# Expert phase: token rows gathered further ahead, and the expert weight reload split into two stages

A Trainium2 kernel in raw Bass, reviewed for correctness before it was run.

## The reference

~~~python
import numpy as np
import jax
import jax.numpy as jnp
def _softmax(x, axis=-1):
    return jax.nn.softmax(x, axis=axis)
def _gelu(x):
    return jax.nn.gelu(x, approximate=True)
def _silu(x):
    return jax.nn.silu(x)
def _sigmoid(x):
    return jax.nn.sigmoid(x)
def _layernorm(x, axis=-1, eps=1e-05):
    m = jnp.mean(x, axis=axis, keepdims=True)
    v = jnp.var(x, axis=axis, keepdims=True)
    return (x - m) / jnp.sqrt(v + eps)
def _scatter_add(tgt, idx, src, axis=0):
    return tgt.at[idx].add(src)
def _segment_sum(src, seg, n):
    return jax.ops.segment_sum(src, seg, n)
kernel_name = 'mk_decoder_preln_d1_seqx_r4_204617'
def setup_inputs(seed: int=0):
    np.random.seed(seed)
    _w = jnp.asarray
    def _rec_inputs():
        import jax
        import jax.numpy as jnp
        _rk = jax.random.key(seed)
        x = -0.0003929 + 0.9999 * jax.random.normal(jax.random.fold_in(_rk, 1), (16, 256, 512), jnp.float32)
        _lenS = 256 - jax.random.randint(jax.random.fold_in(_rk, 7), (16,), 0, max(1, 256 // 4) + 1, jnp.int32)
        _lenS2 = 256 - jax.random.randint(jax.random.fold_in(_rk, 8), (16,), 0, max(1, 256 // 4) + 1, jnp.int32)
        _ctx_2048P = jax.random.normal(jax.random.fold_in(_rk, 11), (16, 16, 512), jnp.float32)
        _ctx_2048c = jax.random.dirichlet(jax.random.fold_in(_rk, 511), 0.3 * jnp.ones((16,), jnp.float32), (16, 256))
        _ctx_2048t = jnp.einsum('bsk,bkd->bsd', _ctx_2048c, _ctx_2048P)
        _ctx_2048t = _ctx_2048t * jax.lax.rsqrt(jnp.mean(jnp.square(_ctx_2048t)) + 1e-12) * 0.953939
        ctx_2048 = 2.81802e-05 + 1.00001 * (_ctx_2048t + 0.3 * jax.random.normal(jax.random.fold_in(_rk, 611), (16, 256, 512), jnp.float32))
        return (x, ctx_2048)
    x, ctx_2048 = _rec_inputs()
    def _L0_attn_setup():
        import jax, jax.numpy as jnp
        import numpy as np
        import math
        D = 512
        H = 16
        KV = 4
        DH = D // H
        REP = H // KV
        LAMBDA_INIT = 0.8 - 0.6 * math.exp(-0.3 * 0)
        ROPE_BASE = 10000.0
        EPS = 1e-05
        def _rope(x, cos, sin):
            x1, x2 = (x[..., ::2], x[..., 1::2])
            c = cos[None, None]
            s = sin[None, None]
            o1 = x1 * c - x2 * s
            o2 = x1 * s + x2 * c
            return jnp.stack([o1, o2], axis=-1).reshape(x.shape)
        def _forward(x, Wq, Wk, Wv, Wo, lambda_q1, lambda_k1, lambda_q2, lambda_k2, gn_w, gn_b):
            B, T, _ = x.shape
            q = (x @ Wq).reshape(B, T, H, 2 * DH).transpose(0, 2, 1, 3)
            k = (x @ Wk).reshape(B, T, KV, 2 * DH).transpose(0, 2, 1, 3)
            v = (x @ Wv).reshape(B, T, KV, 2 * DH).transpose(0, 2, 1, 3)
            q1, q2 = (q[..., :DH], q[..., DH:])
            k1, k2 = (k[..., :DH], k[..., DH:])
            inv = 1.0 / ROPE_BASE ** (jnp.arange(0, DH, 2, dtype=jnp.float32) / DH)
            freqs = jnp.arange(T, dtype=jnp.float32)[:, None] * inv[None, :]
            cos, sin = (jnp.cos(freqs), jnp.sin(freqs))
            q1, q2 = (_rope(q1, cos, sin), _rope(q2, cos, sin))
            k1, k2 = (_rope(k1, cos, sin), _rope(k2, cos, sin))
            k1 = jnp.repeat(k1, REP, axis=1)
            k2 = jnp.repeat(k2, REP, axis=1)
            v = jnp.repeat(v, REP, axis=1)
            mask = jnp.triu(jnp.full((T, T), -jnp.inf, dtype=x.dtype), k=1)[None, None]
            scale = 1.0 / math.sqrt(DH)
            s1 = jnp.einsum('bhtd,bhsd->bhts', q1, k1) * scale + mask
            s2 = jnp.einsum('bhtd,bhsd->bhts', q2, k2) * scale + mask
            a1 = jax.nn.softmax(s1, axis=-1)
            a2 = jax.nn.softmax(s2, axis=-1)
            lam = jnp.exp(jnp.sum(lambda_q1 * lambda_k1)) - jnp.exp(jnp.sum(lambda_q2 * lambda_k2)) + LAMBDA_INIT
            diff = a1 - lam * a2
            out = jnp.einsum('bhts,bhsd->bhtd', diff, v)
            out = out.transpose(0, 2, 1, 3)
            mean = jnp.mean(out, axis=(1, 3), keepdims=True)
            var = jnp.var(out, axis=(1, 3), keepdims=True)
            out = (out - mean) * jax.lax.rsqrt(var + EPS)
            out = out * gn_w.reshape(1, 1, H, 2 * DH) + gn_b.reshape(1, 1, H, 2 * DH)
            out = out.reshape(B, T, 2 * H * DH) * (1.0 - LAMBDA_INIT)
            return out @ Wo
        key = jax.random.key(seed)
        ks = jax.random.split(key, 12)
        B, T = (1, 512)
        s = 0.02
        return {'x': jax.random.normal(ks[0], (B, T, D), jnp.float32), 'Wq': jax.random.normal(ks[1], (D, 2 * H * DH), jnp.float32) * s, 'Wk': jax.random.normal(ks[2], (D, 2 * KV * DH), jnp.float32) * s, 'Wv': jax.random.normal(ks[3], (D, 2 * KV * DH), jnp.float32) * s, 'Wo': jax.random.normal(ks[4], (2 * H * DH, D), jnp.float32) * s, 'lambda_q1': jax.random.normal(ks[5], (DH,), jnp.float32) * 0.1, 'lambda_k1': jax.random.normal(ks[6], (DH,), jnp.float32) * 0.1, 'lambda_q2': jax.random.normal(ks[7], (DH,), jnp.float32) * 0.1, 'lambda_k2': jax.random.normal(ks[8], (DH,), jnp.float32) * 0.1, 'gn_w': jnp.ones((2 * H * DH,), jnp.float32), 'gn_b': jnp.zeros((2 * H * DH,), jnp.float32)}
    _L0_attn_all = _L0_attn_setup()
    _L0_attn_in = {k: v for k, v in _L0_attn_all.items() if k in ('Wq', 'Wk', 'Wv', 'Wo', 'lambda_q1', 'lambda_k1', 'lambda_q2', 'lambda_k2', 'gn_w', 'gn_b')}
    del _L0_attn_all
    def _L0_xattn_setup():
        import jax, jax.numpy as jnp
        import numpy as np
        N, D, L = (8, 256, 512)
        key = jax.random.key(seed)
        ks = jax.random.split(key, 5)
        s = 1.0 / np.sqrt(D)
        return {'X1': jax.random.normal(ks[0], (N, D, L), dtype=jnp.float32), 'X2': jax.random.normal(ks[1], (N, D, L), dtype=jnp.float32), 'QW': jax.random.normal(ks[2], (D, D), dtype=jnp.float32) * s, 'Qb': jnp.zeros((D,), dtype=jnp.float32), 'KW': jax.random.normal(ks[3], (D, D), dtype=jnp.float32) * s, 'Kb': jnp.zeros((D,), dtype=jnp.float32), 'VW': jax.random.normal(ks[4], (D, D), dtype=jnp.float32) * s, 'Vb': jnp.zeros((D,), dtype=jnp.float32)}
    _L0_xattn_all = _L0_xattn_setup()
    _L0_xattn_in = {k: v for k, v in _L0_xattn_all.items() if k in ('QW', 'Qb', 'KW', 'Kb', 'VW', 'Vb')}
    del _L0_xattn_all
    def _L0_ffn_setup():
        import jax, jax.numpy as jnp
        import numpy as np
        B, S, D = (1, 256, 512)
        E, K, F = (64, 8, 192)
        C = 64
        def _moe(x, router_w, w1, v1, w2):
            T = x.shape[0]
            logits = x @ router_w.T
            probs = jax.nn.softmax(logits, axis=-1)
            wts, idx = jax.lax.top_k(probs, K)
            wts = wts / jnp.sum(wts, axis=-1, keepdims=True)
            R = T * K
            e_flat = idx.reshape(-1)
            tok = jnp.arange(R) // K
            order = jnp.argsort(e_flat)
            e_s, tok_s = (e_flat[order], tok[order])
            w_s = wts.reshape(-1)[order]
            counts = jnp.bincount(e_flat, length=E)
            starts = jnp.cumsum(counts) - counts
            pos = jnp.arange(R) - starts[e_s]
            valid = pos < C
            pos_c = jnp.minimum(pos, C - 1)
            xg = jnp.zeros((E, C, D), x.dtype).at[e_s, pos_c].add(jnp.where(valid[:, None], x[tok_s], 0.0))
            h = jax.nn.silu(jnp.einsum('ecd,efd->ecf', xg, w1)) * jnp.einsum('ecd,efd->ecf', xg, v1)
            y = jnp.einsum('ecf,efd->ecd', h, w2)
            yr = y[e_s, pos_c] * jnp.where(valid, w_s, 0.0)[:, None]
            return jnp.zeros((T, D), x.dtype).at[tok_s].add(yr)
        key = jax.random.key(seed)
        k0, k1, k2, k3, k4 = jax.random.split(key, 5)
        return {'hidden_states': jax.random.normal(k0, (B, S, D), jnp.float32), 'router_w': jax.random.normal(k1, (E, D), jnp.float32) * 0.02, 'w1': jax.random.normal(k2, (E, F, D), jnp.float32) * 0.02, 'v1': jax.random.normal(k3, (E, F, D), jnp.float32) * 0.02, 'w2': jax.random.normal(k4, (E, F, D), jnp.float32) * 0.02}
    _L0_ffn_all = _L0_ffn_setup()
    _L0_ffn_in = {k: v for k, v in _L0_ffn_all.items() if k in ('router_w', 'w1', 'v1', 'w2')}
    del _L0_ffn_all
    return {'x': x, 'ctx_2048': ctx_2048, 'L0_attn_Wq': _L0_attn_in['Wq'], 'L0_attn_Wk': _L0_attn_in['Wk'], 'L0_attn_Wv': _L0_attn_in['Wv'], 'L0_attn_Wo': _L0_attn_in['Wo'], 'L0_attn_lambda_q1': _L0_attn_in['lambda_q1'], 'L0_attn_lambda_k1': _L0_attn_in['lambda_k1'], 'L0_attn_lambda_q2': _L0_attn_in['lambda_q2'], 'L0_attn_lambda_k2': _L0_attn_in['lambda_k2'], 'L0_attn_gn_w': _L0_attn_in['gn_w'], 'L0_attn_gn_b': _L0_attn_in['gn_b'], 'L0_xattn_QW': _L0_xattn_in['QW'], 'L0_xattn_Qb': _L0_xattn_in['Qb'], 'L0_xattn_KW': _L0_xattn_in['KW'], 'L0_xattn_Kb': _L0_xattn_in['Kb'], 'L0_xattn_VW': _L0_xattn_in['VW'], 'L0_xattn_Vb': _L0_xattn_in['Vb'], 'L0_ffn_router_w': _L0_ffn_in['router_w'], 'L0_ffn_w1': _L0_ffn_in['w1'], 'L0_ffn_v1': _L0_ffn_in['v1'], 'L0_ffn_w2': _L0_ffn_in['w2']}
def reference(x, ctx_2048, L0_attn_Wq, L0_attn_Wk, L0_attn_Wv, L0_attn_Wo, L0_attn_lambda_q1, L0_attn_lambda_k1, L0_attn_lambda_q2, L0_attn_lambda_k2, L0_attn_gn_w, L0_attn_gn_b, L0_xattn_QW, L0_xattn_Qb, L0_xattn_KW, L0_xattn_Kb, L0_xattn_VW, L0_xattn_Vb, L0_ffn_router_w, L0_ffn_w1, L0_ffn_v1, L0_ffn_w2):
    import jax
    import jax.numpy as jnp
    def _L0_attn_ref(x, Wq, Wk, Wv, Wo, lambda_q1, lambda_k1, lambda_q2, lambda_k2, gn_w, gn_b):
        import jax, jax.numpy as jnp
        import numpy as np
        import math
        D = 512
        H = 16
        KV = 4
        DH = D // H
        REP = H // KV
        LAMBDA_INIT = 0.8 - 0.6 * math.exp(-0.3 * 0)
        ROPE_BASE = 10000.0
        EPS = 1e-05
        def _rope(x, cos, sin):
            x1, x2 = (x[..., ::2], x[..., 1::2])
            c = cos[None, None]
            s = sin[None, None]
            o1 = x1 * c - x2 * s
            o2 = x1 * s + x2 * c
            return jnp.stack([o1, o2], axis=-1).reshape(x.shape)
        def _forward(x, Wq, Wk, Wv, Wo, lambda_q1, lambda_k1, lambda_q2, lambda_k2, gn_w, gn_b):
            B, T, _ = x.shape
            q = (x @ Wq).reshape(B, T, H, 2 * DH).transpose(0, 2, 1, 3)
            k = (x @ Wk).reshape(B, T, KV, 2 * DH).transpose(0, 2, 1, 3)
            v = (x @ Wv).reshape(B, T, KV, 2 * DH).transpose(0, 2, 1, 3)
            q1, q2 = (q[..., :DH], q[..., DH:])
            k1, k2 = (k[..., :DH], k[..., DH:])
            inv = 1.0 / ROPE_BASE ** (jnp.arange(0, DH, 2, dtype=jnp.float32) / DH)
            freqs = jnp.arange(T, dtype=jnp.float32)[:, None] * inv[None, :]
            cos, sin = (jnp.cos(freqs), jnp.sin(freqs))
            q1, q2 = (_rope(q1, cos, sin), _rope(q2, cos, sin))
            k1, k2 = (_rope(k1, cos, sin), _rope(k2, cos, sin))
            k1 = jnp.repeat(k1, REP, axis=1)
            k2 = jnp.repeat(k2, REP, axis=1)
            v = jnp.repeat(v, REP, axis=1)
            mask = jnp.triu(jnp.full((T, T), -jnp.inf, dtype=x.dtype), k=1)[None, None]
            scale = 1.0 / math.sqrt(DH)
            s1 = jnp.einsum('bhtd,bhsd->bhts', q1, k1) * scale + mask
            s2 = jnp.einsum('bhtd,bhsd->bhts', q2, k2) * scale + mask
            a1 = jax.nn.softmax(s1, axis=-1)
            a2 = jax.nn.softmax(s2, axis=-1)
            lam = jnp.exp(jnp.sum(lambda_q1 * lambda_k1)) - jnp.exp(jnp.sum(lambda_q2 * lambda_k2)) + LAMBDA_INIT
            diff = a1 - lam * a2
            out = jnp.einsum('bhts,bhsd->bhtd', diff, v)
            out = out.transpose(0, 2, 1, 3)
            mean = jnp.mean(out, axis=(1, 3), keepdims=True)
            var = jnp.var(out, axis=(1, 3), keepdims=True)
            out = (out - mean) * jax.lax.rsqrt(var + EPS)
            out = out * gn_w.reshape(1, 1, H, 2 * DH) + gn_b.reshape(1, 1, H, 2 * DH)
            out = out.reshape(B, T, 2 * H * DH) * (1.0 - LAMBDA_INIT)
            return out @ Wo
        return _forward(x, Wq, Wk, Wv, Wo, lambda_q1, lambda_k1, lambda_q2, lambda_k2, gn_w, gn_b)
    def _L0_xattn_ref(X1, X2, QW, Qb, KW, Kb, VW, Vb):
        import jax, jax.numpy as jnp
        import numpy as np
        N, D, L = (8, 256, 512)
        q = jnp.einsum('ndl,ed->nle', X1, QW) + Qb
        k = jnp.einsum('ndl,ed->nle', X2, KW) + Kb
        v = jnp.einsum('ndl,ed->nle', X2, VW) + Vb
        scores = jnp.einsum('nqd,nkd->nqk', q, k)
        attn = jax.nn.softmax(scores, axis=-1)
        H = jnp.einsum('nqk,nkd->nqd', attn, v)
        return jnp.swapaxes(H, -1, -2)
    def _L0_ffn_ref(hidden_states, router_w, w1, v1, w2):
        import jax, jax.numpy as jnp
        import numpy as np
        B, S, D = (1, 256, 512)
        E, K, F = (64, 8, 192)
        C = 64
        def _moe(x, router_w, w1, v1, w2):
            T = x.shape[0]
            logits = x @ router_w.T
            probs = jax.nn.softmax(logits, axis=-1)
            wts, idx = jax.lax.top_k(probs, K)
            wts = wts / jnp.sum(wts, axis=-1, keepdims=True)
            R = T * K
            e_flat = idx.reshape(-1)
            tok = jnp.arange(R) // K
            order = jnp.argsort(e_flat)
            e_s, tok_s = (e_flat[order], tok[order])
            w_s = wts.reshape(-1)[order]
            counts = jnp.bincount(e_flat, length=E)
            starts = jnp.cumsum(counts) - counts
            pos = jnp.arange(R) - starts[e_s]
            valid = pos < C
            pos_c = jnp.minimum(pos, C - 1)
            xg = jnp.zeros((E, C, D), x.dtype).at[e_s, pos_c].add(jnp.where(valid[:, None], x[tok_s], 0.0))
            h = jax.nn.silu(jnp.einsum('ecd,efd->ecf', xg, w1)) * jnp.einsum('ecd,efd->ecf', xg, v1)
            y = jnp.einsum('ecf,efd->ecd', h, w2)
            yr = y[e_s, pos_c] * jnp.where(valid, w_s, 0.0)[:, None]
            return jnp.zeros((T, D), x.dtype).at[tok_s].add(yr)
        b, s, d = hidden_states.shape
        x = hidden_states.transpose(1, 0, 2).reshape(s * b, d)
        out = _moe(x, router_w, w1, v1, w2)
        return out.reshape(s, b, d).transpose(1, 0, 2)
    x = x + _L0_attn_ref(_layernorm(x, axis=-1), L0_attn_Wq, L0_attn_Wk, L0_attn_Wv, L0_attn_Wo, L0_attn_lambda_q1, L0_attn_lambda_k1, L0_attn_lambda_q2, L0_attn_lambda_k2, L0_attn_gn_w, L0_attn_gn_b)
    x = x + _L0_xattn_ref(_layernorm(x, axis=-1), ctx_2048, L0_xattn_QW, L0_xattn_Qb, L0_xattn_KW, L0_xattn_Kb, L0_xattn_VW, L0_xattn_Vb)
    x = x + _L0_ffn_ref(_layernorm(x, axis=-1), L0_ffn_router_w, L0_ffn_w1, L0_ffn_v1, L0_ffn_w2)
    return x
_drawn_inputs = setup_inputs
def setup_inputs(seed=0):
    import zlib
    import numpy as np
    out = dict(_drawn_inputs(seed))
    spreads = {'L0_attn_gn_w': (1.0, 0.2),
     'L0_attn_gn_b': (0.0, 0.1),
     'L0_xattn_Qb': (0.0, 0.1),
     'L0_xattn_Kb': (0.0, 2.0),
     'L0_xattn_Vb': (0.0, 0.405)}
    factors = {'L0_attn_lambda_k1': 5.907,
     'L0_attn_lambda_q2': 8.0,
     'L0_attn_lambda_k2': 8.0,
     'L0_ffn_router_w': 8.0,
     'L0_ffn_w1': 8.0,
     'L0_ffn_v1': 8.0,
     'L0_ffn_w2': 8.0}
    for name, (base, spread) in spreads.items():
        noise = np.random.default_rng([zlib.crc32(name.encode()), seed]).standard_normal(out[name].shape)
        drawn = base * np.exp(spread * noise) if base else spread * noise
        out[name] = jnp.asarray(drawn.astype(out[name].dtype))
    for name, factor in factors.items():
        out[name] = (out[name] * factor).astype(out[name].dtype)
    return out
~~~

## The kernel before

This version passed the check below.

Parts that the change does not touch are left out, as marked.

~~~python
import math
from contextlib import ExitStack
import numpy as np
import concourse.bass as bass
from concourse import mybir
FP32 = mybir.dt.float32
BF16 = mybir.dt.bfloat16
I32 = mybir.dt.int32
ALU = mybir.AluOpType
ACT = mybir.ActivationFunctionType
AX = mybir.AxisListType
P = 128
B, T, D = 16, 256, 512
H, KV, DH = 16, 4, 32
TT = T // P
KC = D // P
HD = 2 * DH
UNITS = H // 2
NQK = 2 * H * DH + 2 * KV * DH
NQKV = NQK + KV * HD
ROPE_PARTS = [(0, 512), (512, 512), (1024, 256)]
BANK = 512
EXPERTS, TOPK, FF, CAP = 64, 8, 192, 64
TOKENS = B * T
ROW = D + EXPERTS
PAIRS = EXPERTS // 2
LAMBDA_INIT = 0.8 - 0.6 * math.exp(0.0)
EPS = 1e-5
SCALE = 1.0 / math.sqrt(DH)
MASKED = -1e30
STEPS = [0, 2, 30, 9, 9]
IDENT, TRI, HEADS, COS, SIN, KEY0, SPARE, TAB = 0, 128, 640, 768, 832, 896, 898, 962
GW, GB, QB, KB, VB, LAM, COLS = 0, 8, 16, 18, 20, 22, 150
# ... lines 34 to 67 left out
class Round:
    BANKS = ([0, 1, 2, 3], [4, 5], [6, 7])
# ... lines 70 to 91 left out
ROUNDS = all_rounds()
def build(nc, x, ctx, wqkv, wo, wx, wr, cols, tabs, w13, w2, out, table):
    with ExitStack() as stack:
        psum = stack.enter_context(nc.psum_tensor("psum", [P, 8, BANK], FP32))
        keys = stack.enter_context(nc.sbuf_tensor("keys", [P, B * P], FP32))
        tab = stack.enter_context(nc.sbuf_tensor("tab", [P, TAB], FP32))
        with ExitStack() as st:
            attention(nc, st, psum, x, ctx, wqkv, wo, wx, wr, cols, tabs, out, table, keys, tab)
        with ExitStack() as st:
            experts(nc, st, psum, w13, w2, out, table, keys, tab)
def alone(eng):
    eng.nop(nofuse=True)
def attention(nc, st, psum, x, ctx, wqkv, wo, wx, wr, cols, tabs, out, table, keys, tab):
    def sb(name, shape, dt=FP32):
        return st.enter_context(nc.sbuf_tensor(name, shape, dt))
    def sem(name):
        return st.enter_context(nc.semaphore(name))
# ... lines 109 to 171 left out
    def emptied(eng, ring, name):
        bank, turn = ring[name]
        eng.wait_ge(free[bank], turn + 1)
    def rounds(fori, body):
        for r in range(-1, 2):
            body(r, ROUNDS[r])
        with fori(2, B - 1) as r:
            body(r, ROUNDS["loop"])
        for r in range(B - 1, B + 2):
# ... lines 181 to 184 left out
    def _(sp):
        def rows_of(a, i):
            return a[bass.ds(i * T, T), :].rearrange("(t p) d -> p t d", p=P)
        sp.dma_start(tab[:, :], tabs).then_inc(loaded, 16)
        sp.dma_start(xt[:, :, :], rows_of(x, 0)).then_inc(x_in, 16)
        for dst, src in ((col[:, :], cols), (wqkv_sb[:, :, :], wqkv), (wx_sb[:, :, :, :], wx),
                         (wo_sb[:, :, :], wo), (wr_sb[:, :, :], wr)):
            sp.dma_start(dst, src).then_inc(loaded, 16)
        sp.dma_start(ct[:, :, :], rows_of(ctx, 0)).then_inc(ctx_in, 16)
        def body(r, rd, more=True):
            score, turns, sums = rd.at(r)
            if 3 in rd.stages:
                b = r - 1
                if not rd.first(3):
                    sp.wait_ge(out_done, 16 * b)
                    alone(sp)
                    sp.wait_ge(normed[1], 2 * TT * b)
                    alone(sp)
                sp.dma_start(x1[:, :, :], rows_of(x, b)).then_inc(x1_load, 16)
            if 1 in rd.stages and more:
                sp.wait_ge(normed[0], TT * (r + 2))
                alone(sp)
                sp.dma_start(xt[:, :, :], rows_of(x, r + 2)).then_inc(x_in, 16)
            if 3 in rd.stages and 2 in rd.stages:
                bank, turn = sums["vx1"]
                sp.wait_ge(full[bank], turn)
                alone(sp)
                sp.dma_start(ct[:, :, :], rows_of(ctx, r)).then_inc(ctx_in, 16)
            if 4 in rd.stages:
                sp.wait_ge(row_in, r - 1)
                alone(sp)
                sp.dma_start(rows_of(table, r - 2), row[:, :, :]).then_inc(row_done, 16)
            if 3 in rd.stages:
                emptied(sp, sums, "h1")
                alone(sp)
                sp.dma_start(rows_of(out, r - 1), x1[:, :, :]).then_inc(out_done, 16)
        for r in range(-1, 2):
            body(r, ROUNDS[r])
        with nc.sync.Fori(2, B - 2) as r:
            body(r, ROUNDS["loop"])
        body(B - 2, ROUNDS["loop"], more=False)
# ... lines 226 to 229 left out
    @block.gpsimd
    def _(pool):
        nc.gpsimd.memset(half[:, :], -0.5).then_inc(zeroed, 1)
        nc.gpsimd.memset(kz[:, :, :, :], 0.0).then_inc(zeroed, 1)
        pool.wait_ge(zeroed, 2)
        def body(r, rd):
            score, turns, sums = rd.at(r)
            s1, s2, s3 = (n in rd.stages for n in (1, 2, 3))
            def root(later, b, n):
                k, per = 2 * later + n, (2 * TT if later else TT)
                pool.wait_ge(stats[later], b * per + (n + 1))
                alone(pool)
                nc.gpsimd.tensor_scalar(ve[:, k:k + 1], mv[:, k, 1:2], EPS, None, ALU.add).then_inc(ve_in[later], 1)
                pool.wait_ge(ve_in[later], b * per + (n + 1))
                nc.gpsimd.tensor_tensor(rstd[:, k:k + 1], ve[:, k:k + 1], half[:, 0:1], ALU.pow).then_inc(rooted[later], 1)
            def rope(k):
                lo, n = ROPE_PARTS[k % 3]
                if k % 3 < 2:
                    emptied(pool, sums, ("qa", "qb")[k % 3] + str(k // 3))
                else:
                    pool.wait_ge(k_roped, (r + 1) * TT + (k // 3 + 1))
                nc.gpsimd.tensor_tensor(qk[:, k // 3, lo:lo + n], rope1[:, k % 2, 0:n], rope2[:, k % 2, 0:n],
                                        ALU.add).then_inc(rope_sum, 1)
            if s1:
# ... lines 254 to 264 left out
            if s2:
                emptied(pool, sums, "gvar")
                nc.gpsimd.tensor_tensor(grs[:, :], gve[:, :], half[:, :], ALU.pow).then_inc(groot, 1)
            if s1:
                emptied(pool, sums, "kv0")
                emptied(pool, sums, "kv1")
                if s2:
                    filled(pool, sums, f"pv{UNITS - 1}")
                alone(pool)
                nc.gpsimd.tensor_copy(v[:, :, :], v_next[:, :, :]).then_inc(v_in, 1)
        rounds(nc.gpsimd.Fori, body)
    @block.scalar
    def _(act):
# ... lines 278 to 280 left out
        def body(r, rd):
            score, turns, sums = rd.at(r)
            s1, s2, s3, s4 = (n in rd.stages for n in (1, 2, 3, 4))
            def exponentials(j):
                act.wait_ge(max_in, r * UNITS + (j + 1))
                for t in range(TT):
                    for q in range(4):
                        bank, _ = score[f"s{j}" + ("A" if t == 0 else "BC"[q // 2])]
                        lo, n = (q * P, P) if t == 0 else (q % 2 * T, T)
                        k = 4 * t + q
                        ins = nc.scalar.activation(ex[:, j % 2, q, t * P:t * P + n], psum[:, bank, lo:lo + n], ACT.Exp,
                                                   bias=nm[:, j % 2, k:k + 1], scale=SCALE,
                                                   accum_out=den[:, j % 2, k:k + 1])
# ... lines 294 to 304 left out
            def value(t):
                ps, freed = filled(act, sums, f"kv{t}")
                act.wait_ge(k_roped, (r + 1) * TT + (t + 1))
                nc.scalar.copy(v_next[:, t, :], ps[:, 256:512]).then_inc(freed, 1)
            def halves(ring, name, dst):
                ps, freed = filled(act, ring, name)
                nc.scalar.copy(dst, ps.rearrange("p (a b) -> p a b", a=dst.shape[1])).then_inc(freed, 1)
            def biased(name, n, bias):
                ps, freed = filled(act, sums, name)
                dst = kx if name[0] == "k" else qx
                nc.scalar.activation(dst[:, n, :], ps, ACT.Identity, bias=col[:, bias + n:bias + n + 1]).then_inc(freed, 1)
            unit(0)
            if s3:
# ... lines 318 to 362 left out
    def _(dve):
# ... lines 364 to 380 left out
        def body(r, rd):
# ... lines 382 to 385 left out
            def after(stage, ins):
                steps[stage] += 1
                ins.then_inc(step[stage], 1)
                dve.wait_ge(step[stage], batch[stage] * STEPS[stage] + steps[stage])
            def measure(later, n, src):
                k = 2 * later + n
                after(3 if later else 1, vec.bn_stats(st6[:, k, :], src))
                alone(dve)
                vec.bn_aggr(mv[:, k, :], st6[:, k, :]).then_inc(stats[later], 1)
            def normalise(later, n, src, dst):
                k, per = 2 * later + n, (2 * TT if later else TT)
                dve.wait_ge(rooted[later], batch[3 if later else 1] * per + (n + 1))
                vec.tensor_scalar(dst, src, mv[:, k, 0:1], rstd[:, k:k + 1], ALU.subtract, ALU.mult).then_inc(normed[later], 1)
            def halves(ring, name, dst):
                ps, freed = filled(dve, ring, name)
                vec.tensor_copy(dst, ps.rearrange("p (a b) -> p a b", a=dst.shape[1])).then_inc(freed, 1)
            def rope(k):
                t, part = divmod(k, 3)
# ... lines 404 to 407 left out
                g, h = n // DH, DH // 2
                src = ps[:, 0:n].rearrange("p (g d) -> p g d", d=DH)
                a = rope1[:, k % 2, 0:n].rearrange("p (g d) -> p g d", d=DH)
                b = rope2[:, k % 2, 0:n].rearrange("p (g d) -> p g d", d=DH)
                cos = tab[:, COS + t * DH:COS + (t + 1) * DH]
                sin = tab[:, SIN + t * DH:SIN + (t + 1) * DH]
                vec.tensor_tensor(b[:, :, 0:h], src[:, :, h:DH], sin[:, 0:h].unsqueeze(1).broadcast_to([P, g, h]), ALU.mult)
                vec.tensor_tensor(b[:, :, h:DH], src[:, :, 0:h], sin[:, h:DH].unsqueeze(1).broadcast_to([P, g, h]), ALU.mult)
                ins = vec.tensor_tensor(a, src, cos.unsqueeze(1).broadcast_to([P, g, DH]), ALU.mult)
                ins.then_inc(freed if part < 2 else k_roped, 1)
            def maxima(j):
# ... lines 419 to 469 left out
            def choose():
# ... lines 471 to 474 left out
                after(4, vec.tensor_scalar(prob[:, 1, :], pexp[:, 1, :], rr[:, 1:2], None, ALU.mult))
                alone(dve)
                vec.max(top[:, 0, :], prob[:, 0, :])
                after(4, vec.max(top[:, 1, :], prob[:, 1, :]))
# ... lines 479 to 546 left out
            def gap8():
                if s1:
                    rope(5)
                if s4:
                    ps, freed = filled(dve, turns, "keyT")
                    after(4, vec.tensor_scalar(keycol[:, :], keycol[:, :], -1.0, None, ALU.add))
                    alone(dve)
                    vec.tensor_copy(keys[:, bass.ds((r - 2) * P, P)], ps[:, 0:P]).then_inc(freed, 1)
                if s3:
                    for t in range(TT):
# ... lines 557 to 571 left out
            if s2:
                emptied(dve, sums, f"oT{UNITS - 1}")
                alone(dve)
                for j in range(UNITS):
                    ins = vec.bn_aggr(gmv[:, j, :], go6[:, j, :])
# ... lines 577 to 687 left out
            if s1:
                pe.wait_ge(normed[0], (r + 2) * TT)
                for n in range(2):
                    turn(f"xnT{n}", [xn[:, t, c * P:(c + 1) * P] for c in (2 * n, 2 * n + 1) for t in range(TT)])
            unit(3)
            if s1:
                emptied(pe, turns, "xnT0")
                emptied(pe, turns, "xnT1")
                qkv(0, 0)
            if s4:
                pe.wait_ge(normed[1], (r - 1) * (2 * TT))
                for n in range(2):
                    turn(f"rT{n}", [row[:, t, c * P:(c + 1) * P] for c in (2 * n, 2 * n + 1) for t in range(TT)])
            if s1:
                qkv(0, 1)
            unit(4)
            if s3:
                pe.wait_ge(normed[1], (r - 1) * (2 * TT) + TT)
                for n in range(2):
                    product(f"qx{n}", [[(wx_sb[:, 0, t, n * P:(n + 1) * P], xn2[:, t, :]) for t in range(TT)]])
                context_v(0)
            if s4:
                emptied(pe, turns, "rT0")
                emptied(pe, turns, "rT1")
                for t in range(TT):
                    product(f"route{t}", [[(rT[:, c, t * P:(t + 1) * P], wr_sb[:, c, :]) for c in range(KC)]], EXPERTS)
            unit(5)
            if s3:
                for name in ("kx0", "kx1", "qx0", "qx1"):
                    emptied(pe, sums, name)
                for q in range(4):
                    ps, done = begin(pe, score, f"x{q}")
                    mm(ps, qx[:, 0, q * P:(q + 1) * P], kx[:, 0, :], True, False)
                    mm(ps, qx[:, 1, q * P:(q + 1) * P], kx[:, 1, :], False, True).then_inc(done, 1)
            if s1:
                qkv(0, 2)
                qkv(1, 0)
            unit(6)
            if s3:
                context_v(1)
            unit(7)
            if s3:
                turn_weights(0)
                turn_weights(1)
            if s1:
                qkv(1, 1)
            if s3:
                turn_weights(2)
                turn_weights(3)
            unit(8)
            if s1:
                qkv(1, 2)
            if s4:
                pe.wait_ge(row_in, r - 1)
                turn("keyT", [keyed[:, :, :].rearrange("p a b -> p (a b)")])
            if s3:
                emptied(pe, turns, "pT2")
                emptied(pe, turns, "pT3")
                emptied(pe, sums, "vx0")
                emptied(pe, sums, "vx1")
                for n in range(2):
                    product(f"h{n}", [[(vx[:, k, n * P:(n + 1) * P], prT[:, k, :]) for k in range(4)]])
            unit(9)
            if s1:
                pe.wait_ge(rope_sum, (r + 2) * (3 * TT))
                turn("kT", [qk[:, t, (UNITS + g) * P:(UNITS + g + 1) * P] for g in range(2) for t in range(TT)])
                turn_queries(0)
            unit(10)
            if s1:
                for n in range(1, 4):
                    turn_queries(n)
            if s2:
                heads = tab[:, HEADS:HEADS + P]
                pe.wait_ge(gstat, r + 1)
                product("gmean", [[(heads, gmv[:, :, 0])]], UNITS)
                emptied(pe, sums, "gmean")
                product("gvar", [[(heads, gdev[:, :])]], UNITS)
            if s1:
                emptied(pe, turns, "qT2")
                emptied(pe, turns, "qT3")
            for ring in (score, turns, sums):
                ring.ended()
        rounds(nc.tensor.Fori, body)
    block_context.__exit__(None, None, None)
def experts(nc, st, psum, w13, w2, out, table, keys, tab):
    def sb(name, shape, dt=FP32):
        return st.enter_context(nc.sbuf_tensor(name, shape, dt))
    def sem(name):
        return st.enter_context(nc.semaphore(name))
    def pairs(fori, pair):
        for n in range(SLOTS):
            pair(n, 0, n)
        with fori(1, PAIRS // SLOTS - 1) as i:
            for n in range(SLOTS):
                pair(i * SLOTS + n, i, n)
        for n in range(SLOTS):
            pair(PAIRS - SLOTS + n, PAIRS // SLOTS - 1, n, SLOTS - n)
    SLOTS = 4
    w13_sb = [sb(f"w13_sb{n}", [P, 2, KC * 2 * FF]) for n in range(SLOTS)]
    w2a_sb = [sb(f"w2a_sb{n}", [P, 2, D]) for n in range(SLOTS)]
    w2b_sb = [sb(f"w2b_sb{n}", [FF - P, 2, D]) for n in range(SLOTS)]
    ident = tab[:, IDENT:IDENT + P]
    firsts = sb("firsts", [P, CAP])
    both = sb("both", [EXPERTS, 2 * CAP])
    slot = sb("slot", [EXPERTS, CAP])
    sloti, low, high = (sb(n, [EXPERTS, CAP], I32) for n in ("sloti", "low", "high"))
    held = sb("held", [EXPERTS, CAP])
    rowf = sb("rowf", [EXPERTS, 2, CAP])
    tmp, rows_to = sb("tmp", [EXPERTS, CAP]), sb("rows_to", [EXPERTS, CAP])
    from_idx = sb("from_idx", [P, PAIRS], I32)
    to_idx = sb("to_idx", [CAP, EXPERTS], I32)
    gidx = [sb(f"gidx{n}", [P, 1], I32) for n in range(SLOTS)]
    sidx = [sb(f"sidx{n}", [CAP, 1], I32) for n in range(2)]
    gx = [sb(f"gx{n}", [P, ROW]) for n in range(SLOTS)]
    wcol = [sb(f"wcol{n}", [P, 1]) for n in range(SLOTS)]
    gxT = [sb(f"gxT{n}", [P, KC, P]) for n in range(2)]
    eh = [sb(f"eh{n}", [P, FF]) for n in range(2)]
    sig, gate = ([sb(f"{name}{n}", [P, FF]) for n in range(2)] for name in ("sig", "gate"))
    g = [sb(f"g{n}", [P, FF]) for n in range(2)]
    gT = [sb(f"gT{n}", [P, 2, P]) for n in range(2)]
    y = [sb(f"y{n}", [P, D]) for n in range(SLOTS)]
    zeros = sb("zeros", [CAP, D])
    pick, joined = sem("pick"), sem("joined")
    picked_out, rows_in, index_in = sem("picked_out"), sem("rows_in"), sem("index_in")
    zero_in, zero_out = sem("zero_in"), sem("zero_out")
    w_in = [sem(f"w_in{n}") for n in range(SLOTS)]
    idx_in, sidx_in, added = sem("idx_in"), sem("sidx_in"), sem("added")
    gx_in = [sem(f"gx_in{n}") for n in range(SLOTS)]
    gx_turned, gxT_in, wcol_in = sem("gx_turned"), sem("gxT_in"), sem("wcol_in")
    hidden, eh_in, g_in, g_turned, gT_in, y_full, y_in = (
        sem(n) for n in ("hidden", "eh_in", "g_in", "g_turned", "gT_in", "y_full", "y_in"))
    moe_step = sem("moe_step")
    turn_ps = [psum[:, n, :] for n in range(2)]
    hidden_ps = [psum[:, 2 + n, 0:2 * FF] for n in range(2)]
    gate_ps = [psum[:, 4 + n, 0:2 * P] for n in range(2)]
    y_ps = [psum[:, 6 + n, :] for n in range(2)]
    with nc.Block() as block:
        @block.sync
        def _(sp):
            def weights(k, n):
                e = bass.ds(2 * k, 2)
                for dst, src in ((w13_sb[n][:, :, :], w13[e]), (w2a_sb[n][:, :, :], w2[e, 0:P, :]),
                                 (w2b_sb[n][:, :, :], w2[e, P:FF, :])):
                    sp.dma_start(dst, src.rearrange("h p f -> p h f")).then_inc(w_in[n], 16)
            for n in range(SLOTS):
                weights(n, n)
            sp.wait_ge(zero_in, 1)
            sp.dma_start(out[TOKENS:TOKENS + CAP, :], zeros[:, :]).then_inc(zero_out, 16)
            sp.wait_ge(pick, 8)
            sp.dma_start(both[:, 0:CAP], firsts[0:EXPERTS, :]).then_inc(joined, 16)
            sp.dma_start(both[:, CAP:2 * CAP], firsts[EXPERTS:P, :]).then_inc(joined, 16)
            with nc.sync.Fori(0, PAIRS // SLOTS - 1) as i:
                for n in range(SLOTS):
                    sp.wait_ge(y_full, i * SLOTS + (n + 1))
                    alone(sp)
                    weights(i * SLOTS + (SLOTS + n), n)
        @block.gpsimd
        def _(pool):
            nc.gpsimd.memset(zeros[:, :], 0.0).then_inc(zero_in, 1)
            pool.wait_ge(zero_out, 16)
            pool.wait_ge(index_in, 2)
            def fetch(k, n):
                nc.gpsimd.tensor_copy(gidx[n][:, :], from_idx[:, bass.ds(k, 1)]).then_inc(idx_in, 1)
                pool.wait_ge(idx_in, k + 1)
                alone(pool)
                nc.gpsimd.indirect_dma_start(
                    out=gx[n][:, :], out_offset=None, in_=table,
                    in_offset=bass.IndirectOffsetOnAxis(ap=gidx[n][:, 0:1], axis=0)).then_inc(gx_in[n], 16)
            def add(k, n, h, first):
                if not first or h:
                    pool.wait_ge(added, k * 32 + 16 * h)
                    alone(pool)
                nc.gpsimd.tensor_copy(sidx[h][:, :], to_idx[:, bass.ds(2 * k + h, 1)]).then_inc(sidx_in, 1)
                pool.wait_ge(sidx_in, 2 * k + (h + 1))
                alone(pool)
                nc.gpsimd.indirect_dma_start(
                    out=out, out_offset=bass.IndirectOffsetOnAxis(ap=sidx[h][:, 0:1], axis=0),
                    in_=y[n][h * CAP:(h + 1) * CAP, :], in_offset=None, compute_op=ALU.add).then_inc(added, 16)
            def pair(k, i, n, left=SLOTS):
                pool.wait_ge(y_in, k + 1)
                alone(pool)
                first = isinstance(k, int) and k == 0
                add(k, n, 0, first)
                if left > 3:
                    fetch(k + 3, (n + 3) % SLOTS)
                add(k, n, 1, first)
            for n in range(3):
                fetch(n, n)
            pairs(nc.gpsimd.Fori, pair)
            pool.wait_ge(added, PAIRS * 32)
        @block.scalar
        def _(act):
            def tokens(k, n):
                act.wait_ge(gx_turned, k + 1)
                nc.scalar.copy(gxT[n % 2][:, :, :], turn_ps[n % 2].rearrange("p (c s) -> p c s", c=KC)).then_inc(gxT_in, 1)
            def exponential(k, n):
                act.wait_ge(hidden, k + 1)
                nc.scalar.activation(eh[n % 2][:, :], hidden_ps[n % 2][:, 0:FF], ACT.Exp, scale=-1.0).then_inc(eh_in, 1)
            def gated(k, n):
                act.wait_ge(g_turned, k + 1)
                nc.scalar.copy(gT[n % 2][:, 0, :], gate_ps[n % 2][:, 0:P])
                nc.scalar.copy(gT[n % 2][0:FF - P, 1, :], gate_ps[n % 2][0:FF - P, P:2 * P]).then_inc(gT_in, 1)
            tokens(0, 0)
            exponential(0, 0)
            tokens(1, 1)
            def pair(k, i, n, left=SLOTS):
                if left > 1:
                    exponential(k + 1, n + 1)
                gated(k, n)
                if left > 2:
                    tokens(k + 2, n + 2)
            pairs(nc.scalar.Fori, pair)
        @block.vector
        def _(dve):
            vec = nc.vector
            rounds = CAP // 8
            def earliest(src, dst, call):
                for r in range(rounds):
                    vec.max(dst[:, 8 * r:8 * r + 8], src).then_inc(pick, 1)
                    dve.wait_ge(pick, call * rounds + r + 1)
                    if r < rounds - 1:
                        vec.match_replace(src, dst[:, 8 * r:8 * r + 8], src, 0.0).then_inc(picked_out, 1)
                        dve.wait_ge(picked_out, call * (rounds - 1) + r + 1)
            earliest(keys[:, :], firsts[:, :], 0)
            dve.wait_ge(joined, 32)
            earliest(both[:, :], slot[:, :], 1)
            done = [0]
            def then(ins):
                done[0] += 1
                ins.then_inc(rows_in, 1)
                dve.wait_ge(rows_in, done[0])
            then(vec.tensor_scalar(sloti[:, :], slot[:, :], -1.0, float(TOKENS), ALU.mult, ALU.add))
            then(vec.tensor_scalar(low[:, :], sloti[:, :], B - 1, 8, ALU.bitwise_and, ALU.logical_shift_left))
            then(vec.tensor_scalar(high[:, :], sloti[:, :], 4, T - 1, ALU.logical_shift_right, ALU.bitwise_and))
            then(vec.tensor_tensor(tmp[:, :], low[:, :], high[:, :], ALU.add))
            then(vec.tensor_scalar(held[:, :], slot[:, :], 0.5, None, ALU.is_gt))
            then(vec.tensor_tensor(rowf[:, 0, :], tmp[:, :], held[:, :], ALU.mult))
            then(vec.tensor_copy(rowf[:, 1, :], rowf[:, 0, :]))
            then(vec.tensor_tensor(tmp[:, :], tab[0:EXPERTS, SPARE:SPARE + CAP], held[:, :], ALU.mult))
            then(vec.tensor_tensor(tmp[:, :], tab[0:EXPERTS, SPARE:SPARE + CAP], tmp[:, :], ALU.subtract))
            then(vec.tensor_tensor(rows_to[:, :], tmp[:, :], rowf[:, 0, :], ALU.add))
            dve.wait_ge(index_in, 1)
            dup = turn_ps[0][:, 0:EXPERTS].rearrange("p (k e) -> p k e", e=2)
            vec.tensor_copy(from_idx[0:CAP, :], dup[0:CAP, :, 0])
            vec.tensor_copy(from_idx[CAP:P, :], dup[CAP:P, :, 1])
            vec.tensor_copy(to_idx[:, :], turn_ps[1][0:CAP, 0:EXPERTS]).then_inc(index_in, 1)
            def silu(k, i, n):
                m = n % SLOTS
                dve.wait_ge(gx_in[m], i * 16 + (n // SLOTS * 16 + 16))
                alone(dve)
                vec.tensor_copy(wcol[m][0:CAP, :], gx[m][0:CAP, bass.ds(D + 2 * k, 1)])
                vec.tensor_copy(wcol[m][CAP:P, :], gx[m][CAP:P, bass.ds(D + 1 + 2 * k, 1)]).then_inc(wcol_in, 1)
                dve.wait_ge(eh_in, k + 1)
                alone(dve)
                vec.tensor_scalar(sig[n % 2][:, :], eh[n % 2][:, :], 1.0, None, ALU.add).then_inc(moe_step, 1)
                dve.wait_ge(moe_step, 3 * k + 1)
                vec.reciprocal(gate[n % 2][:, :], sig[n % 2][:, :]).then_inc(moe_step, 1)
                dve.wait_ge(moe_step, 3 * k + 2)
                vec.tensor_tensor(sig[n % 2][:, :], hidden_ps[n % 2][:, 0:FF], gate[n % 2][:, :], ALU.mult).then_inc(moe_step, 1)
                dve.wait_ge(moe_step, 3 * k + 3)
                vec.tensor_tensor(g[n % 2][:, :], hidden_ps[n % 2][:, FF:2 * FF], sig[n % 2][:, :], ALU.mult).then_inc(g_in, 1)
            silu(0, 0, 0)
            def pair(k, i, n, left=SLOTS):
                if left > 1:
                    silu(k + 1, i, n + 1)
                dve.wait_ge(wcol_in, k + 1)
                if not isinstance(k, int) or k >= SLOTS:
                    dve.wait_ge(added, k * 32 - (SLOTS - 1) * 32)
                dve.wait_ge(y_full, k + 1)
                vec.tensor_scalar(y[n][:, :], y_ps[n % 2], wcol[n][:, 0:1], None, ALU.mult).then_inc(y_in, 1)
            pairs(nc.vector.Fori, pair)
        @block.tensor
        def _(pe):
            mm = nc.tensor.matmul
            pe.wait_ge(rows_in, 10)
            nc.tensor.transpose(turn_ps[0][:, 0:EXPERTS], rowf[:, :, :].rearrange("e a s -> e (a s)"), ident[0:EXPERTS, 0:EXPERTS])
            nc.tensor.transpose(turn_ps[1][0:CAP, 0:EXPERTS], rows_to[:, :], ident[0:EXPERTS, 0:EXPERTS]).then_inc(index_in, 1)
            pe.wait_ge(index_in, 2)
            def turn_tokens(k, i, n):
                m = n % SLOTS
                pe.wait_ge(gx_in[m], i * 16 + (n // SLOTS * 16 + 16))
                for c in range(KC):
                    ins = nc.tensor.transpose(turn_ps[n % 2][:, c * P:(c + 1) * P], gx[m][:, c * P:(c + 1) * P], ident)
                ins.then_inc(gx_turned, 1)
            def hidden_layer(k, i, n):
                m = n % SLOTS
                pe.wait_ge(gxT_in, k + 1)
                pe.wait_ge(w_in[m], i * 48 + (n // SLOTS * 48 + 48))
                alone(pe)
                for c in range(KC):
                    for h in range(2):
                        s = slice(h * CAP, (h + 1) * CAP)
                        ins = mm(hidden_ps[n % 2][s, :], gxT[n % 2][:, c, s], w13_sb[m][:, h, c * 2 * FF:(c + 1) * 2 * FF],
                                 start=(c == 0), stop=(c == KC - 1), skip_group_check=True)
                ins.then_inc(hidden, 1)
            def turn_gated(k, n):
                pe.wait_ge(g_in, k + 1)
                nc.tensor.transpose(gate_ps[n % 2][:, 0:P], g[n % 2][:, 0:P], ident)
                nc.tensor.transpose(gate_ps[n % 2][0:FF - P, P:2 * P], g[n % 2][:, P:FF], ident).then_inc(g_turned, 1)
            def output_layer(k, n):
                pe.wait_ge(gT_in, k + 1)
                alone(pe)
                for lo, w in ((0, w2a_sb), (P, w2b_sb)):
                    rows = P if lo == 0 else FF - P
                    for h in range(2):
                        s = slice(h * CAP, (h + 1) * CAP)
                        ins = mm(y_ps[n % 2][s, :], gT[n % 2][0:rows, lo // P, s], w[n][:, h, :],
                                 start=(lo == 0), stop=(lo > 0), skip_group_check=True)
                ins.then_inc(y_full, 1)
            turn_tokens(0, 0, 0)
            hidden_layer(0, 0, 0)
            turn_tokens(1, 0, 1)
            def pair(k, i, n, left=SLOTS):
                if left > 1:
                    hidden_layer(k + 1, i, n + 1)
                turn_gated(k, n)
                if left > 2:
                    turn_tokens(k + 2, i, n + 2)
                output_layer(k, n)
            pairs(nc.tensor.Fori, pair)
def constants():
    tabs = np.zeros((P, TAB), np.float32)
    tabs[:, IDENT:IDENT + P] = np.eye(P)
    tri = np.where(np.arange(P)[None, :] > np.arange(P)[:, None], MASKED, 0.0)
    tabs[:, TRI:TRI + 4 * P] = np.tile(tri, (1, 4))
    tabs[:, HEADS:HEADS + P] = np.kron(np.eye(P // HD), np.full((HD, HD), 1.0 / HD))
    inv = (1.0 / np.float32(10000.0) ** (np.arange(0, DH, 2, dtype=np.float32) / np.float32(DH))).astype(np.float32)
    angle = (np.arange(T, dtype=np.float32)[:, None] * inv[None, :]).astype(np.float32).astype(np.float64)
    for t in range(TT):
        a = angle[t * P:(t + 1) * P]
        tabs[:, COS + t * DH:COS + (t + 1) * DH] = np.concatenate([np.cos(a), np.cos(a)], 1)
        tabs[:, SIN + t * DH:SIN + (t + 1) * DH] = np.concatenate([-np.sin(a), np.sin(a)], 1)
        tabs[:, KEY0 + t] = TOKENS - B * (t * P + np.arange(P))
    tabs[:, SPARE:SPARE + CAP] = TOKENS + np.arange(CAP)
    return tabs
def chunks(w):
    return np.ascontiguousarray(w.reshape(-1, P, w.shape[-1]).transpose(1, 0, 2))
def kernel(x, ctx_2048, L0_attn_Wq, L0_attn_Wk, L0_attn_Wv, L0_attn_Wo, L0_attn_lambda_q1, L0_attn_lambda_k1,
           L0_attn_lambda_q2, L0_attn_lambda_k2, L0_attn_gn_w, L0_attn_gn_b, L0_xattn_QW, L0_xattn_Qb, L0_xattn_KW,
           L0_xattn_Kb, L0_xattn_VW, L0_xattn_Vb, L0_ffn_router_w, L0_ffn_w1, L0_ffn_v1, L0_ffn_w2):
    import concourse.bacc as bacc
    from concourse.bass_utils import run_bass_kernel_spmd
    heads = np.array([[4 * (2 * (j // 4) + h) + j % 4 for h in range(2)] for j in range(UNITS)]).reshape(-1)
    pairs = np.concatenate([np.arange(0, DH, 2), np.arange(1, DH, 2)])
    inner = np.concatenate([i * DH + pairs for i in range(2)])
    q_cols = (heads[:, None] * HD + inner[None, :]).reshape(-1)
    k_cols = (np.arange(KV)[:, None] * HD + inner[None, :]).reshape(-1)
    o_rows = (heads[:, None] * HD + np.arange(HD)[None, :]).reshape(-1)
    a = {k: np.asarray(w) for k, w in locals().items() if k.startswith("L0_")}
    def columns(v):
        return v.reshape(-1, P).T
    lams = np.concatenate([a[f"L0_attn_lambda_{n}"] for n in ("q1", "k1", "q2", "k2")])
    cols = np.concatenate([columns(a["L0_attn_gn_w"][o_rows]), columns(a["L0_attn_gn_b"][o_rows]),
                           columns(a["L0_xattn_Qb"]), columns(a["L0_xattn_Kb"]), columns(a["L0_xattn_Vb"]),
                           np.broadcast_to(lams, (P, 4 * DH))], axis=1)
    w13 = np.concatenate([a["L0_ffn_w1"], a["L0_ffn_v1"]], axis=1)
    w13 = w13.transpose(0, 2, 1).reshape(EXPERTS, KC, P, 2 * FF).transpose(0, 2, 1, 3)
    arrays = {
        "x": np.asarray(x).reshape(TOKENS, D),
        "ctx": np.asarray(ctx_2048).reshape(TOKENS, D),
        "wqkv": chunks(np.concatenate([a["L0_attn_Wq"][:, q_cols], a["L0_attn_Wk"][:, k_cols], a["L0_attn_Wv"]], 1)),
        "wo": chunks(a["L0_attn_Wo"][o_rows]),
        "wx": np.stack([chunks(a[f"L0_xattn_{n}W"].T) for n in "QKV"], 1),
        "wr": chunks(a["L0_ffn_router_w"].T),
        "cols": cols,
        "tabs": constants(),
        "w13": w13.reshape(EXPERTS, P, KC * 2 * FF),
        "w2": a["L0_ffn_w2"].reshape(EXPERTS, FF, D),
    }
    arrays = {k: np.ascontiguousarray(v) for k, v in arrays.items()}
    nc = bacc.Bacc("TRN2", target_bir_lowering=False, num_devices=1)
    args = [nc.dram_tensor(k, v.shape, FP32, kind="ExternalInput").ap() for k, v in arrays.items()]
    out = nc.dram_tensor("out", (TOKENS + CAP, D), FP32, kind="ExternalOutput").ap()
    table = nc.dram_tensor("table", (TOKENS, ROW), FP32, kind="Internal").ap()
    build(nc, *args, out, table)
    r = run_bass_kernel_spmd(nc, [arrays], core_ids=[0])
    return r.results[0]["out"][:TOKENS].reshape(B, T, D)
~~~

## The change

The expert phase walks 32 pairs of experts through four buffer slots. The change gathers the token rows of pair k + 5 while pair k is being added, reusing a `gx` slot as soon as its rows have been turned and its routing weights copied out. It also reloads `w13_sb` once the hidden layer has read it, and leaves only the `w2` parts to wait for the output layer. The last eight pairs are unrolled so that the deeper prefetch can stop at pair 31.

~~~diff
--- before.py
+++ after.py
@@ -776,13 +776,13 @@
         return st.enter_context(nc.semaphore(name))
     def pairs(fori, pair):
         for n in range(SLOTS):
             pair(n, 0, n)
-        with fori(1, PAIRS // SLOTS - 1) as i:
+        with fori(1, PAIRS // SLOTS - 2) as i:
             for n in range(SLOTS):
                 pair(i * SLOTS + n, i, n)
-        for n in range(SLOTS):
-            pair(PAIRS - SLOTS + n, PAIRS // SLOTS - 1, n, SLOTS - n)
+        for k in range(PAIRS - 2 * SLOTS, PAIRS):
+            pair(k, k // SLOTS, k % SLOTS, PAIRS - k)
     SLOTS = 4
     w13_sb = [sb(f"w13_sb{n}", [P, 2, KC * 2 * FF]) for n in range(SLOTS)]
     w2a_sb = [sb(f"w2a_sb{n}", [P, 2, D]) for n in range(SLOTS)]
     w2b_sb = [sb(f"w2b_sb{n}", [FF - P, 2, D]) for n in range(SLOTS)]
@@ -823,25 +823,29 @@
     y_ps = [psum[:, 6 + n, :] for n in range(2)]
     with nc.Block() as block:
         @block.sync
         def _(sp):
-            def weights(k, n):
-                e = bass.ds(2 * k, 2)
-                for dst, src in ((w13_sb[n][:, :, :], w13[e]), (w2a_sb[n][:, :, :], w2[e, 0:P, :]),
-                                 (w2b_sb[n][:, :, :], w2[e, P:FF, :])):
-                    sp.dma_start(dst, src.rearrange("h p f -> p h f")).then_inc(w_in[n], 16)
+            def first_weights(k, n):
+                sp.dma_start(w13_sb[n][:, :, :], w13[bass.ds(2 * k, 2)].rearrange("h p f -> p h f")).then_inc(w_in[n], 16)
+            def second_weights(k, n):
+                for dst, lo, hi in ((w2a_sb[n], 0, P), (w2b_sb[n], P, FF)):
+                    sp.dma_start(dst[:, :, :], w2[bass.ds(2 * k, 2), lo:hi, :].rearrange("h p f -> p h f")).then_inc(w_in[n], 16)
             for n in range(SLOTS):
-                weights(n, n)
+                first_weights(n, n)
+                second_weights(n, n)
             sp.wait_ge(zero_in, 1)
             sp.dma_start(out[TOKENS:TOKENS + CAP, :], zeros[:, :]).then_inc(zero_out, 16)
             sp.wait_ge(pick, 8)
             sp.dma_start(both[:, 0:CAP], firsts[0:EXPERTS, :]).then_inc(joined, 16)
             sp.dma_start(both[:, CAP:2 * CAP], firsts[EXPERTS:P, :]).then_inc(joined, 16)
             with nc.sync.Fori(0, PAIRS // SLOTS - 1) as i:
                 for n in range(SLOTS):
+                    sp.wait_ge(hidden, i * SLOTS + (n + 1))
+                    alone(sp)
+                    first_weights(i * SLOTS + (SLOTS + n), n)
                     sp.wait_ge(y_full, i * SLOTS + (n + 1))
                     alone(sp)
-                    weights(i * SLOTS + (SLOTS + n), n)
+                    second_weights(i * SLOTS + (SLOTS + n), n)
         @block.gpsimd
         def _(pool):
             nc.gpsimd.memset(zeros[:, :], 0.0).then_inc(zero_in, 1)
             pool.wait_ge(zero_out, 16)
@@ -862,18 +866,21 @@
                 alone(pool)
                 nc.gpsimd.indirect_dma_start(
                     out=out, out_offset=bass.IndirectOffsetOnAxis(ap=sidx[h][:, 0:1], axis=0),
                     in_=y[n][h * CAP:(h + 1) * CAP, :], in_offset=None, compute_op=ALU.add).then_inc(added, 16)
-            def pair(k, i, n, left=SLOTS):
+            def pair(k, i, n, left=PAIRS):
                 pool.wait_ge(y_in, k + 1)
                 alone(pool)
                 first = isinstance(k, int) and k == 0
                 add(k, n, 0, first)
-                if left > 3:
-                    fetch(k + 3, (n + 3) % SLOTS)
+                if left > SLOTS + 1:
+                    fetch(k + (SLOTS + 1), (n + 1) % SLOTS)
                 add(k, n, 1, first)
-            for n in range(3):
+            for n in range(SLOTS):
                 fetch(n, n)
+            pool.wait_ge(gx_turned, 1)
+            pool.wait_ge(wcol_in, 1)
+            fetch(SLOTS, 0)
             pairs(nc.gpsimd.Fori, pair)
             pool.wait_ge(added, PAIRS * 32)
         @block.scalar
         def _(act):
@@ -889,9 +896,9 @@
                 nc.scalar.copy(gT[n % 2][0:FF - P, 1, :], gate_ps[n % 2][0:FF - P, P:2 * P]).then_inc(gT_in, 1)
             tokens(0, 0)
             exponential(0, 0)
             tokens(1, 1)
-            def pair(k, i, n, left=SLOTS):
+            def pair(k, i, n, left=PAIRS):
                 if left > 1:
                     exponential(k + 1, n + 1)
                 gated(k, n)
                 if left > 2:
@@ -946,9 +953,9 @@
                 vec.tensor_tensor(sig[n % 2][:, :], hidden_ps[n % 2][:, 0:FF], gate[n % 2][:, :], ALU.mult).then_inc(moe_step, 1)
                 dve.wait_ge(moe_step, 3 * k + 3)
                 vec.tensor_tensor(g[n % 2][:, :], hidden_ps[n % 2][:, FF:2 * FF], sig[n % 2][:, :], ALU.mult).then_inc(g_in, 1)
             silu(0, 0, 0)
-            def pair(k, i, n, left=SLOTS):
+            def pair(k, i, n, left=PAIRS):
                 if left > 1:
                     silu(k + 1, i, n + 1)
                 dve.wait_ge(wcol_in, k + 1)
                 if not isinstance(k, int) or k >= SLOTS:
@@ -996,9 +1003,9 @@
                 ins.then_inc(y_full, 1)
             turn_tokens(0, 0, 0)
             hidden_layer(0, 0, 0)
             turn_tokens(1, 0, 1)
-            def pair(k, i, n, left=SLOTS):
+            def pair(k, i, n, left=PAIRS):
                 if left > 1:
                     hidden_layer(k + 1, i, n + 1)
                 turn_gated(k, n)
                 if left > 2:
~~~

## The check

The check is the build for the chip, then a run in the instruction-level simulator with its race detector on. The run must end, and the outputs must be finite and agree with the reference within bounds. The ways it can end:

A. it passes
B. a data race: two accesses to the same memory (SBUF, PSUM or DRAM) that nothing orders, a PSUM bank conflict among them
C. a semaphore race: a wait that different increments can meet, or an increment or clear that is not ordered with a wait and can change what the wait sees
D. deadlock or hang: instructions wait on each other for ever, whether the build finds the cycle, the simulator stops, or the run times out
E. NaN or inf turns up in an output or on the way
F. wrong values: finite, but they differ from the reference by more than the check allows
G. a read of memory that was never written or still holds another tile's data, or an access out of bounds
H. the build refuses the kernel: no space, an operand or instruction that the hardware rules do not allow, or a check of the builder such as low-precision accumulation
I. the chip stops the program with an error

## The review, before the run

**Gather slots, the riskiest place.** `fetch(k + (SLOTS + 1), (n + 1) % SLOTS)` overwrites `gx` and `gidx` of pair k+1 during pair k. Three earlier uses of that slot must be over.

- PE reads `gx` in `turn_tokens(k+1)`. In PE order this precedes `output_layer(k)`, whose last matmul raises `y_full`. DVE waits `y_full >= k+1` before the multiply that raises `y_in`, and Pool waits `y_in >= k+1`.
- DVE reads `gx` in the two `wcol` copies of `silu(k+1)`. DVE `pair(k)` runs `silu(k+1)` before the `y` multiply, so the `y_in` increment comes after them on one in-order engine. The old code already relies on this order: three copies fill `from_idx` and `to_idx` with one increment on the last.
- The gather DMA of pair k+1 reads `gidx` and writes `gx`. Its completion is observed through `gx_in[m]` by both PE and DVE before the events above.

The extra `fetch(SLOTS, 0)` has no `y_in` behind it. It waits `gx_turned >= 1` (transposes of pair 0 done) and `wcol_in >= 1` (copies of pair 0 done). Both follow `gx_in[0] >= 16`, so `gidx[0]` is free too.

**Gather counts.** The fetches are 0..3, then 4, then 5..8 from the first four pairs. The loop `fori(1, 6)` covers k=4..23 and fetches 9..28. In the tail, `left = 32 - k > 5` holds for k=24, 25, 26 and fetches 29, 30, 31. That makes 32 in order, matching `idx_in >= k+1`. The largest dynamic column is 28 of 32.

**`gx_in` waits.** The next increment on a slot is issued only after both PE and DVE have passed their waits for the previous value. `i*16 + (n//SLOTS*16 + 16)` stays right in the tail because i = k//4 and n = k%4.

**Weights.** `first_weights` for k+4 waits `hidden >= k+1`. That increment is on the last matmul that reads `w13_sb[n]`. `second_weights` waits `y_full >= k+1`, after the last read of `w2a_sb`/`w2b_sb`. All three DMAs add 16 to `w_in[n]`, and PE waits for multiples of 48, hence for all three. The early 16 for k+4 arrives after PE has passed the wait of pair k, so it cannot meet that wait. The output layer has no wait of its own on `w_in`, but the hidden layer's 48 covers `w2`. SP trips i=0..6 load pairs 4..31.

**Order that the later gather used to supply.** The other buffers need to hold without it.

- `y_ps`: `output_layer(k)` needs `g_in` from `silu(k)`, which follows the multiply of k-2 on DVE.
- `hidden_ps` and `eh`: `hidden_layer(k+1)` follows `output_layer(k-1)`, which depends on `silu(k-1)`.
- `turn_ps`: `turn_tokens(k+2)` follows `hidden_layer(k)`, which waited on `gxT_in`.
- `gxT`, `g`, `gT`, `gate_ps` close the same way through PE order.
- `y` keeps its wait on `added`, (k-3)*32. `sidx` keeps its wait on all earlier adds.

**Deadlock.** Pool's new waits need only pair 0's gather, PE's transposes and DVE's copies, none of which needs fetch 4. At pair k, rows through k+4 are already requested, while PE needs k+2. SP waits for `hidden` and then `y_full` of the same pair, and PE produces them in that order.

**Tail.** `left` runs 8..1 there. The guards `left > 1` and `left > 2` suppress pairs 32 and 33 on ACT, DVE and PE. The `isinstance(k, int)` tests behave for k=24..31.

**Build and numerics.** No tile, shape, dtype or PSUM region changes. The DMAs are the same three per pair. Scatter-add order is unchanged, so the sums are too. The new double wait before a Pool copy has the same form as `zero_out`/`index_in` before fetch 0.

The place that deserves the least trust is the reuse of `gx[(n+1)%4]`, which leans on DVE program order between the `wcol` copies and `y_in`.

Chances: A 90%, B 4%, C 2%, D 1%, E 0.5%, F 1%, G 0.5%, H 0.5%, I 0.5%.

Forecast: A

## The result

The version passed the check.

## Which parts matter

Each of these was run through the same check:

- the change without its part at lines 871 to 876 (from `if left > 3:`) of the kernel before: passed the check

## Why

The build, the run and the race detector were all clean, so the account below is the order that the code gives.

**Reuse of a gather slot.** In pair k, `fetch(k + (SLOTS + 1), (n + 1) % SLOTS)` writes the slot that held pair k+1.
- On PE, `turn_tokens(k+1)` comes before `output_layer(k)`, whose last matmul raises `y_full`.
- On DVE, `silu(k+1)`, with its two `wcol` copies, comes before the multiply that raises `y_in`, and that multiply waits with `dve.wait_ge(y_full, k + 1)`.
- Pool starts the pair with `pool.wait_ge(y_in, k + 1)`, so both readers are done.
- Both readers had waited on `gx_in` for the earlier gather, so `gidx` is free too.

A distance of six would aim at pair k+2's slot. Nothing makes DVE's `wcol` copies from that slot finish by then, so the write would race (not run).

**The fifth gather before the loop.** No `y_in` stands in front of `fetch(SLOTS, 0)`. `pool.wait_ge(gx_turned, 1)` and `pool.wait_ge(wcol_in, 1)` take its place. Without them, `gx[0]` could be overwritten while PE and DVE read pair 0. The 16 of pair 4 could also meet a wait meant for pair 0 (not run).

**Trip counts.** Five gathers go out first. Pairs 0 to 3 fetch 5 to 8. `fori(1, PAIRS // SLOTS - 2)` covers pairs 4 to 23 and fetches 9 to 28. In the tail, `PAIRS - k` is above 5 only for pairs 24, 25 and 26, which fetch 29, 30 and 31.
- Had the loop kept its old end, pair 27 would have asked for column 32 of a 32-column `from_idx` (not run).
- Had the default stayed `left=SLOTS`, `4 > 5` would be false in pairs 0 to 23. Row set 5 would then never be fetched. PE, in `turn_tokens(5)`, would wait on `gx_in[1]` before `output_layer(3)`, so `y_full` would not reach 4, and Pool would stop at `y_in >= 4` (not run).

**The split weight reload.** `first_weights` waits for `hidden`, raised by the last matmul that reads `w13_sb[n]`. `second_weights` waits for `y_full`, raised by the last read of both `w2` parts. PE still waits for whole multiples of 48 on `w_in`. The early 16 for pair k+4 comes only after the wait of pair k has passed. Moving the `w2` loads up to `hidden` as well could overwrite weights that `output_layer` has yet to read (not run).

**The run with a part left out.** Without the part at lines 871 to 876, Pool fetches at distance three again, after a prologue of three. Under the new tail, `left > 3` holds up to pair 28, which fetches 31, so the count still closes. That version passed. It shows that the split reload and the longer tail pass the check without the deeper gather.

**Not settled.** No failing variant is shown, so no run proves that the two prologue waits, or any other single line, are needed. The deeper gather was not run with the old reload. Nothing shows whether the change saves time.

## On a chip

No run on a chip is shown. The slot reuse rests on the `wcol` reads having finished before a later Vector instruction raises `y_in`; the Trainium skill's page "VectorE: DVE Perf Modes" warns that the drain between Vector instructions is no data-visibility fence, though its measured cases are a read after a write, while here a read comes first and several semaphore waits lie between.

## The review in hindsight

The forecast was right. The deciding step was the trace of the reused slot through both readers: PE by way of `y_full`, and DVE by way of "DVE `pair(k)` runs `silu(k+1)` before the `y` multiply". That closed one of the places where the change shortens the distance between a read and the next write; the earlier `w13_sb` reload is another.

The count "32 in order, matching `idx_in >= k+1`" closed the other likely fault, since it took the changed loop end, the changed default of `left` and the new tail together. The separate look at `fetch(SLOTS, 0)` mattered as well, because that gather has no `y_in` in front of it.

The run with the old gather restored fits the review's treatment of the weight split and the tail as sound on their own. It does not test the place the review trusted least, the reuse of `gx[(n+1)%4]`; only the pass of the whole version bears on that. No real flaw was found in the review's steps.

## What to carry to other kernels

When a prefetch goes deeper, find for each reused slot the last reader on every engine, and follow the semaphore chain from that reader to the new write; treat fetches issued before the loop apart, since the loop's wait does not guard them. Count the fetches over prologue, loop and tail together, and check the guards and their defaults with numbers. When a reload is split so that part of it starts earlier, check that each part waits for its own last reader and that the consumer still waits for the full total, because a partial DMA count does not say which bytes have landed.
